# Start-up phase of a fused attention plus LoRA-FFN kernel: bias products, low-rank chain, weight placement and early instruction order reworked

A Trainium2 kernel in raw Bass, reviewed for correctness before it was run.

## The reference

~~~python
import numpy as np
import jax
import jax.numpy as jnp
def _softmax(x, axis=-1):
    return jax.nn.softmax(x, axis=axis)
def _gelu(x):
    return jax.nn.gelu(x, approximate=True)
def _silu(x):
    return jax.nn.silu(x)
def _sigmoid(x):
    return jax.nn.sigmoid(x)
def _layernorm(x, axis=-1, eps=1e-05):
    m = jnp.mean(x, axis=axis, keepdims=True)
    v = jnp.var(x, axis=axis, keepdims=True)
    return (x - m) / jnp.sqrt(v + eps)
def _scatter_add(tgt, idx, src, axis=0):
    return tgt.at[idx].add(src)
def _segment_sum(src, seg, n):
    return jax.ops.segment_sum(src, seg, n)
kernel_name = 'mk_prb_d1_jaxref_r4_43d43f'
def setup_inputs(seed: int=0):
    np.random.seed(seed)
    _w = jnp.asarray
    def _L0_attn_setup():
        import jax, jax.numpy as jnp
        import numpy as np
        DIM = 256
        B, S = (4, 1024)
        key = jax.random.key(seed)
        ks = jax.random.split(key, 7)
        s = 1.0 / np.sqrt(DIM)
        return {'x': jax.random.normal(ks[0], (B, S, DIM), dtype=jnp.float32), 'wq': jax.random.uniform(ks[1], (DIM, DIM), minval=-s, maxval=s, dtype=jnp.float32), 'bq': jax.random.uniform(ks[2], (DIM,), minval=-s, maxval=s, dtype=jnp.float32), 'wk': jax.random.uniform(ks[3], (DIM, DIM), minval=-s, maxval=s, dtype=jnp.float32), 'bk': jax.random.uniform(ks[4], (DIM,), minval=-s, maxval=s, dtype=jnp.float32), 'wv': jax.random.uniform(ks[5], (DIM, DIM), minval=-s, maxval=s, dtype=jnp.float32), 'bv': jax.random.uniform(ks[6], (DIM,), minval=-s, maxval=s, dtype=jnp.float32)}
    _L0_attn_in = _L0_attn_setup()
    def _L0_ffn_setup():
        import jax, jax.numpy as jnp
        import numpy as np
        ALPHA = 1.0
        key = jax.random.key(seed)
        ks = jax.random.split(key, 7)
        B, S, IN, OUT = (8, 2048, 256, 256)
        RANK, DDIM, UDIM = (4, 100, 50)
        return {'hidden_states': jax.random.normal(ks[0], (B, S, IN), dtype=jnp.float32), 'W': jax.random.normal(ks[1], (OUT, IN), dtype=jnp.float32) * 0.02, 'b': jax.random.normal(ks[2], (OUT,), dtype=jnp.float32) * 0.02, 'lora_down': jax.random.normal(ks[3], (RANK, DDIM), dtype=jnp.float32) * 0.1, 'lora_up': jax.random.normal(ks[4], (UDIM, RANK), dtype=jnp.float32) * 0.1, 'down_aux': jax.random.normal(ks[5], (DDIM, IN), dtype=jnp.float32) * 0.03, 'up_aux': jax.random.normal(ks[6], (OUT, UDIM), dtype=jnp.float32) * 0.03}
    _L0_ffn_in = _L0_ffn_setup()
    _d = {'L0_attn_x': _L0_attn_in['x'], 'L0_attn_wq': _L0_attn_in['wq'], 'L0_attn_bq': _L0_attn_in['bq'], 'L0_attn_wk': _L0_attn_in['wk'], 'L0_attn_bk': _L0_attn_in['bk'], 'L0_attn_wv': _L0_attn_in['wv'], 'L0_attn_bv': _L0_attn_in['bv'], 'L0_ffn_W': _L0_ffn_in['W'], 'L0_ffn_b': _L0_ffn_in['b'], 'L0_ffn_lora_down': _L0_ffn_in['lora_down'], 'L0_ffn_lora_up': _L0_ffn_in['lora_up'], 'L0_ffn_down_aux': _L0_ffn_in['down_aux'], 'L0_ffn_up_aux': _L0_ffn_in['up_aux']}
    _x0 = _d['L0_attn_x']
    _d['L0_attn_x'] = jax.random.normal(jax.random.fold_in(jax.random.key(seed), 1), (8, 1024, 256), dtype=_x0.dtype)
    del _x0
    return _d
def reference(L0_attn_x, L0_attn_wq, L0_attn_bq, L0_attn_wk, L0_attn_bk, L0_attn_wv, L0_attn_bv, L0_ffn_W, L0_ffn_b, L0_ffn_lora_down, L0_ffn_lora_up, L0_ffn_down_aux, L0_ffn_up_aux):
    def _L0_attn_ref(x, wq, bq, wk, bk, wv, bv):
        import jax, jax.numpy as jnp
        import numpy as np
        DIM = 256
        B, S = (4, 1024)
        scale = x.shape[-1] ** (-0.5)
        q = x @ wq.T + bq
        k = x @ wk.T + bk
        v = x @ wv.T + bv
        scores = jnp.einsum('bqd,bkd->bqk', q, k) * scale
        attn = jax.nn.softmax(scores, axis=-1)
        return jnp.einsum('bqk,bkd->bqd', attn, v)
    def _L0_ffn_ref(hidden_states, W, b, lora_down, lora_up, down_aux, up_aux):
        import jax, jax.numpy as jnp
        import numpy as np
        ALPHA = 1.0
        lilora_weight = up_aux @ (lora_up @ (lora_down @ down_aux))
        base = jnp.einsum('bsi,oi->bso', hidden_states, W) + b
        delta = jnp.einsum('bsi,oi->bso', hidden_states, lilora_weight)
        return base + ALPHA * delta
    x = L0_attn_x
    xn = _layernorm(x, axis=-1)
    x = x + _L0_attn_ref(xn, L0_attn_wq, L0_attn_bq, L0_attn_wk, L0_attn_bk, L0_attn_wv, L0_attn_bv) + _L0_ffn_ref(xn, L0_ffn_W, L0_ffn_b, L0_ffn_lora_down, L0_ffn_lora_up, L0_ffn_down_aux, L0_ffn_up_aux)
    return x
_drawn_inputs = setup_inputs
def setup_inputs(seed=0):
    import zlib
    import numpy as np
    out = dict(_drawn_inputs(seed))
    spreads = {}
    factors = {'L0_attn_wq': 4.408,
     'L0_attn_bq': 8.0,
     'L0_attn_wk': 4.331,
     'L0_attn_bk': 64.0,
     'L0_ffn_b': 2.923,
     'L0_ffn_lora_down': 2.965,
     'L0_ffn_lora_up': 3.319,
     'L0_ffn_down_aux': 3.093,
     'L0_ffn_up_aux': 3.071,
     'L0_attn_bv': 3.235}
    for name, (base, spread) in spreads.items():
        noise = np.random.default_rng([zlib.crc32(name.encode()), seed]).standard_normal(out[name].shape)
        drawn = base * np.exp(spread * noise) if base else spread * noise
        out[name] = jnp.asarray(drawn.astype(out[name].dtype))
    for name, factor in factors.items():
        out[name] = (out[name] * factor).astype(out[name].dtype)
    return out
~~~

## The kernel before

This version passed the check below.

Parts that the change does not touch are left out, as marked.

~~~python
import concourse.bass as bass
from concourse import mybir
from contextlib import ExitStack
def attention_plus_lora_ffn(
    nc: bass.Bass,
    x: bass.AP,
    x_t_in: bass.AP,
    wq: bass.AP,
    wk: bass.AP,
    wv_t: bass.AP,
    bv: bass.AP,
    ffn_w_t: bass.AP,
    ffn_b: bass.AP,
    down_aux: bass.AP,
    up_aux_t_in: bass.AP,
    small_in: bass.AP,
    out: bass.AP,
):
    f32 = mybir.dt.float32
    f32r = mybir.dt.float32r
    ALU = mybir.AluOpType
    ACT = mybir.ActivationFunctionType
    AXIS = mybir.AxisListType.X
    B, S, D = x.shape
    PT = 128
    BANK = 512
    TILES = S // PT
    DT = D // PT
    Q = BANK
    QT = Q // PT
    CHUNKS = S // Q
    RAW = 2
    HELD = TILES - RAW
    ORDER = (4, 5, 6, 7, 2, 3, 0, 1)
    PAIRS = TILES // 2
    ONES = 2
    LINE = 512
    V_ROW = D + 32
    BLOCK = 32
    QUADS = PT // BLOCK
    RANK = 4
    DDIM = down_aux.shape[0]
    UDIM = up_aux_t_in.shape[0]
    SMALL = small_in.shape[1]
    SCALE = float(D) ** -0.5
    EPS = 1e-5
    DMA = 16
    HALVES = [(h, d) for h in range(2) for d in range(DT)]
    NT = len(HALVES)
    NG = 2 * NT + TILES
    EARLY = 2
    STAGES = ((0, 2), (2, 4), (4, 8))
    x_v = x.rearrange("b (p n) d -> b p (n d)", n=TILES)
    x_t_v = x_t_in.rearrange("b (t p) k -> b p t k", p=PT)
    out_v = out.rearrange("b (p n) d -> b p n d", n=TILES)
    def rows(w):
        return w.rearrange("(t p) n -> p t n", p=PT)
    def row_for_all(v):
        return v.rearrange("(a n) -> a n", a=1).partition_broadcast(PT).rearrange("p a n -> p (a n)")
    ctx = ExitStack()
    with ctx:
        def sb(name, shape, dt=f32):
            return ctx.enter_context(nc.sbuf_tensor(name, shape, dt))
        def operand(name, shape):
            return ctx.enter_context(nc.sbuf_tensor(name, shape, f32r, align_bytes=LINE))
        def bank(name):
            return ctx.enter_context(nc.psum_tensor(name, [PT, BANK], f32))
        def sem(name):
            return ctx.enter_context(nc.semaphore(name))
        small = sb("small", [PT, SMALL])
        bq_col = small[:, 0:DT]
        bk_col = small[:, DT:2 * DT]
        lora_down_t = small[0:DDIM, 2 * DT:2 * DT + RANK]
        lora_up_t = small[0:RANK, 2 * DT + RANK:2 * DT + RANK + UDIM]
        bias_all = sb("bias_all", [PT, D])
        identity = sb("identity", [PT, PT])
        minus_half = sb("minus_half", [PT, TILES])
        minus_one = sb("minus_one", [PT, TILES])
        eps_all = sb("eps_all", [PT, TILES])
        a_hi = operand("a_hi", [PT, DT, D])
        a_lo = operand("a_lo", [PT, DT, D])
        vf_hi = operand("vf_hi", [PT, DT, 2 * D])
        vf_lo = operand("vf_lo", [PT, DT, 2 * D])
        e_row = sb("e_row", [PT, D])[:, :]
        b_parts = sb("b_parts", [PT, DT + 1])
        z_bias = b_parts[:, 0:DT]
        e_const = b_parts[:, DT:DT + 1]
        x_sb = [sb(f"x_sb{i}", [PT, TILES, D]) for i in range(2)]
        x_t = sb("x_t", [PT, DT, S])
        xn = x_t[:, :, :].rearrange("p t (n d) -> p (t n) d", d=D)
        prod = sb("prod", [PT, TILES, D])
        stat_rows = prod[:, :, :].rearrange("p (s n) d -> p s (n d)", s=2)
        base = [sb(f"base{i}", [PT, TILES, D]) for i in range(2)]
# ... lines 94 to 116 left out
        max_col = sb("max_col", [PT, Q // BLOCK])
        s = sb("s", [PT, TILES, Q])
        raw = sb("raw", [PT, RAW, Q])
        p_hi_sb = operand("p_hi", [PT, TILES, Q])
        p_lo_sb = operand("p_lo", [PT, TILES, Q])
        p_sum_inv = sb("p_sum_inv", [PT, 2])
        wk_sb, wq_sb, wv_t_sb, ffn_t_sb = (s[:, i, :].rearrange("p (t n) -> p t n", t=DT) for i in range(4))
        early = base[1]
        bv_all, ffn_b_all = (early[:, i, :] for i in range(2))
        up_aux_t = early[0:UDIM, 2, :]
        bq_wide = early[:, 3, :].rearrange("p (t n) -> p t n", t=DT)
        down_aux_sb = early[0:DDIM, 4, :]
        low_rank = early[0:RANK, 6, :]
        mid_rank = early[0:UDIM, 7, :]
        s_ps = [bank(f"s_ps{i}") for i in range(4)]
        o_ps = [bank(f"o_ps{i}") for i in range(2)]
        g_ps = [bank(f"g_ps{i}") for i in range(2)]
        x0_loaded = [sem(f"x0_loaded{j}") for j in range(4)]
        x_loaded = [sem(f"x_loaded{i}") for i in range(2)]
        x_t_loaded = sem("x_t_loaded")
        wk_loaded = sem("wk_loaded")
        wq_loaded = sem("wq_loaded")
        small_loaded = sem("small_loaded")
        lora_loaded = sem("lora_loaded")
        wv_loaded = sem("wv_loaded")
        ffn_loaded = sem("ffn_loaded")
        bias_loaded = sem("bias_loaded")
        stored = [sem(f"stored{c}") for c in range(CHUNKS)]
        last_stored = [sem(f"last_stored{i}") for i in range(QT)]
        zeroed = sem("zeroed")
        ones_made = sem("ones_made")
        identity_made = sem("identity_made")
        bq_spread = sem("bq_spread")
        bias_made = sem("bias_made")
        a_mm = sem("a_mm")
        e_row_mm = sem("e_row_mm")
        b_parts_mm = sem("b_parts_mm")
        low_rank_mm = sem("low_rank_mm")
        mid_rank_mm = sem("mid_rank_mm")
        delta_mm = sem("delta_mm")
        a_hi_made = sem("a_hi_made")
        a_lo_made = sem("a_lo_made")
        e_row_made = sem("e_row_made")
        b_parts_made = sem("b_parts_made")
        wv_hi_made = sem("wv_hi_made")
        wv_lo_made = sem("wv_lo_made")
        low_rank_made = sem("low_rank_made")
        mid_rank_made = sem("mid_rank_made")
        ffn_summed = sem("ffn_summed")
        ffn_hi_made = sem("ffn_hi_made")
        ffn_lo_made = sem("ffn_lo_made")
        stats_made = sem("stats_made")
        mean_var_made = sem("mean_var_made")
# ... lines 170 to 231 left out
        def pair(ap):
            return ap.rearrange("p (m n) -> p m n", m=2)
        TURN_BANKS = (g_ps[0], g_ps[1], g_ps[1], s_ps[3])
        FIRST_V_BANKS = (o_ps[0], g_ps[0], o_ps[0], o_ps[0])
        FIRST_Z_BANKS = (s_ps[0], s_ps[1], o_ps[1], o_ps[0])
        FIRST_FFN_BANKS = (o_ps[0], o_ps[1], o_ps[0], o_ps[1])
        RANK_BANK = s_ps[3]
        WARM = 24
        def group_bank(k):
            return g_ps[k % 2]
        def rstd_count(b):
            return len(STAGES) + b
        def stage_of(tile):
            return [first <= tile < end for first, end in STAGES].index(True)
        def prods(b):
            return PAIRS * (b + 1)
        def pair_of_columns(j):
            return slice(2 * j * PT, (2 * j + 2) * PT)
        LAST = CHUNKS * B - 1
        def score_bank(n):
            return (s_ps + g_ps + s_ps[0:RAW])[n]
        def sum_bank(b, t):
            if TILES * b + t < TILES * B - QT:
                return o_ps[t % 2]
            return (s_ps[0:2] + o_ps)[t % QT]
        def p_pair(g, parts, j):
            if g < LAST:
# ... lines 259 to 266 left out
        V_GROUPS = {0: (8, 9), 1: (10, 11), 2: (12, 13), 3: (14, 15)}
        FIRST_PLACES = [{0: (0, 1), 1: (2, 3), 2: (4, 5), 3: (6, 7)}, V_GROUPS]
        PLACES = [{1: (4, 5), 2: (6, 7)}, V_GROUPS]
# ... lines 270 to 273 left out
        def groups_begun(g, n):
            b, c = divmod(g, CHUNKS)
            count = groups(b, NG - 1) if b else 0
            for turn in range(c):
                for place in range(4):
                    count += len(groups_at(b, turn, place))
            return count + sum(k % 2 <= n % 2 for k in groups_at(b, c, 0))
        block = ctx.enter_context(nc.Block())
        @block.sync
        def _(sp):
            def load_first(j):
                n = TILES // 4
                sp.dma_start(x_sb[0][:, j * n:(j + 1) * n, :],
                             x_v[0, :, j * n * D:(j + 1) * n * D].rearrange("p (n d) -> p n d", d=D))\
                  .then_inc(x0_loaded[j], DMA)
            load_first(0)
            sp.dma_start(wk_sb, rows(wk)).then_inc(wk_loaded, DMA)
            load_first(1)
            sp.dma_start(wq_sb, rows(wq)).then_inc(wq_loaded, DMA)
            sp.dma_start(wv_t_sb, rows(wv_t)).then_inc(wv_loaded, DMA)
            load_first(2)
            load_first(3)
            sp.dma_start(ffn_t_sb, rows(ffn_w_t)).then_inc(ffn_loaded, DMA)
            sp.dma_start(down_aux_sb, down_aux).then_inc(lora_loaded, DMA)
            sp.dma_start(up_aux_t, up_aux_t_in).then_inc(lora_loaded, DMA)
            sp.dma_start(bv_all, row_for_all(bv)).then_inc(bias_loaded, DMA)
            sp.dma_start(ffn_b_all, row_for_all(ffn_b)).then_inc(bias_loaded, DMA)
            def load(b):
                if b > 1:
                    if b - 2 < EARLY:
                        sp.wait_ge(xn_made, PAIRS + TILES * (b - 2))
                        sp.wait_ge(first_xn_made, PAIRS)
                    else:
                        sp.wait_ge(stats_made, TILES * (b - 1))
                        sp.wait_ge(prod_made, prods(b - 2))
                    sp.wait_ge(x_bias_made, b - 1)
                sp.dma_start(x_sb[b % 2][:, :, :], x_v[b, :, :].rearrange("p (n d) -> p n d", d=D))\
                  .then_inc(x_loaded[b % 2], DMA)
            def load_t(b):
                if b == EARLY:
                    sp.wait_ge(group_mm, groups(EARLY - 1, NT - 1))
                    sp.wait_ge(prod_made, prods(EARLY - 1))
                else:
                    sp.wait_ge(xt_lo_made, 2 * (b - EARLY))
                sp.dma_start(x_t[:, :, :], x_t_v[b, :, :, :]).then_inc(x_t_loaded, DMA)
            def store(b, c):
                sp.wait_ge(out_made, TILES * b + QT * (c + 1))
                t = slice(QT * c, QT * (c + 1))
                sp.dma_start(out_v[b, :, t, :], base[b % 2][:, t, :]).then_inc(stored[c], DMA)
            load(1)
            load(2)
# ... lines 325 to 331 left out
            for t in range(TILES - QT, TILES):
                sp.wait_ge(out_made, TILES * (B - 1) + t + 1)
                sp.dma_start(out_v[B - 1, :, t, :], base[(B - 1) % 2][:, t, :]).then_inc(last_stored[t % QT], DMA)
            for c in range(CHUNKS):
                sp.wait_ge(stored[c], DMA * (B - (c == CHUNKS - 1)))
            for tile_stored in last_stored:
                sp.wait_ge(tile_stored, DMA)
        @block.gpsimd
        def _(pool):
            nc.gpsimd.memset(identity[:, :], 0.0).then_inc(zeroed, 1)
            nc.gpsimd.memset(minus_half[:, :], -0.5).then_inc(zeroed, 1)
            nc.gpsimd.memset(eps_all[:, :], EPS).then_inc(zeroed, 1)
            nc.gpsimd.memset(minus_one[:, :], -1.0).then_inc(zeroed, 1)
            pool.wait_ge(zeroed, 1)
            nc.gpsimd.affine_select(out=identity[:, :], in_=identity[:, :], compare_op=ALU.not_equal, fill=1.0,
                                    base=0, pattern=[[-1, PT]], channel_multiplier=1).then_inc(identity_made, 1)
            for v in v_hi:
                nc.gpsimd.memset(v[:, :, D:D + ONES].bitcast(f32), 1.0).then_inc(ones_made, 1)
            pool.wait_ge(zeroed, 4)
            def make_rstd(b, stage=0):
# ... lines 352 to 397 left out
            def make_raw_prod(b):
                pool.wait_ge(x_loaded[b % 2], DMA * ((b + 1) // 2))
                pool.wait_ge(x_t_normed, 2 * (b - EARLY + 1))
                for i in range(TILES // 2):
# ... lines 402 to 404 left out
            def make_e_raw(b):
                pool.wait_ge(e_sum_made, TILES * (b + 1))
                pool.wait_ge(e_row_sum_made, 1)
                wait(pool, e_made, b if b > EARLY else 0)
                nc.gpsimd.tensor_tensor(e_scaled[:, :], e_sum[:, :], rstd[b % 2], ALU.mult).then_inc(e_scaled_made, 1)
                nc.gpsimd.tensor_tensor(e_shift[:, :], shift_rstd[b % 2][:, :], e_row_sum[:, :].to_broadcast([PT, TILES]),
                                        ALU.mult).then_inc(e_shift_made, 1)
                pool.wait_ge(e_scaled_made, b - EARLY + 1)
                pool.wait_ge(e_shift_made, b - EARLY + 1)
                nc.gpsimd.tensor_tensor(e_raw[:, :], e_scaled[:, :], e_shift[:, :], ALU.add).then_inc(e_raw_made, 1)
            def norm_x_t(b, h):
                n = 2 * (b - EARLY) + h + 1
# ... lines 417 to 425 left out
            def make_xt_lo(b, h):
                pool.wait_ge(xt_hi_made, 2 * (b - EARLY) + h + 1)
                nc.gpsimd.tensor_tensor(xt_lo[b % 2][:, :, half(h)], x_t[:, :, half(h)],
                                        xt_hi[b % 2][:, :, half(h)].bitcast(f32), ALU.subtract)\
                  .then_inc(xt_lo_made, 1)
            def make_p_lo(g, pairs=PAIRS):
                for j in range(pairs):
                    pool.wait_ge(p_hi_made, PAIRS * g + j + 1)
                    nc.gpsimd.tensor_tensor(p_pair(g, p_lo_sb, j), s_pair(j), p_pair(g, p_hi_sb, j).bitcast(f32),
                                            ALU.subtract).then_inc(p_lo_made, 1)
            def shift_raw(g):
                pool.wait_ge(raw_made, RAW * (g + 1))
                pool.wait_ge(top_made, g + 1)
                wait(pool, p_lo_made, PAIRS * g)
                nc.gpsimd.tensor_tensor(s[:, 0:RAW, :], raw[:, :, :],
                                        top[:, :].unsqueeze(1).to_broadcast([PT, RAW, Q]), ALU.subtract)\
                  .then_inc(raw_shifted, 1)
            make_rstd(0, 0)
            make_rstd(0, 1)
            pool.wait_ge(e_row_made, 1)
            pool.wait_ge(first_xn_made, 2)
            make_first_prod(0, 0)
            make_first_prod(0, 1)
            make_rstd(0, 2)
            make_first_prod(0, 2)
            make_first_prod(0, 3)
            pool.wait_ge(bias_loaded, 2 * DMA)
            nc.gpsimd.tensor_tensor(bias_all[:, :], bv_all, ffn_b_all, ALU.add).then_inc(bias_made, 1)
            pool.wait_ge(bias_made, 1)
            make_x_bias(0)
            make_rstd(1)
            pool.wait_ge(ffn_hi_made, 1)
            nc.gpsimd.tensor_tensor(vf_lo[:, :, D:2 * D], ffn_t_sb, vf_hi[:, :, D:2 * D].bitcast(f32),
                                    ALU.subtract).then_inc(ffn_lo_made, 1)
            for j in range(PAIRS):
# ... lines 461 to 488 left out
                    make_xt_lo(b + 2, 0)
                    if b + 3 < B:
                        make_rstd(b + 3)
                    make_xt_lo(b + 2, 1)
        @block.scalar
        def _(act):
            act.dma_start(small[:, :], small_in).then_inc(small_loaded, DMA)
            def make_xn(n):
                act.wait_ge(shift_rstd_made, stage_of(n) + 1)
                nc.scalar.activation(xn[:, n, :], x_sb[0][:, n, :], ACT.Identity, bias=shift_rstd[0][:, n:n + 1],
                                     scale=rstd[0][:, n:n + 1]).then_inc(xn_made, 1)
            def turned_hi(j):
                act.wait_ge(turned_mm, j + 1)
                nc.scalar.activation(xt_hi[0][:, :, pair_of_columns(j)], two(TURN_BANKS[j][:, :]), ACT.Copy)\
                  .then_inc(turned_hi_made, 1)
            def first_v_hi(j):
                act.wait_ge(first_v_mm, j + 1)
                nc.scalar.activation(v_hi[0][:, 2 * j:2 * j + 2, 0:D], pair(FIRST_V_BANKS[j][:, :]), ACT.Copy)\
                  .then_inc(first_v_hi_made, 1)
            def make_z_hi(ps, h, d):
                return nc.scalar.activation(zt_hi[:, d, half(h)], ps[:, :], ACT.Identity, bias=z_bias[:, d:d + 1])
            def first_z_hi(k):
                act.wait_ge(first_z_mm, k + 1)
                make_z_hi(FIRST_Z_BANKS[k], *HALVES[k]).then_inc(first_z_hi_made, 1)
            def make_second_xn(n):
# ... lines 514 to 517 left out
                nc.scalar.activation(xn[:, n, :], x_sb[1][:, n, :], ACT.Identity, bias=shift_rstd[1][:, n:n + 1],
                                     scale=rstd[1][:, n:n + 1]).then_inc(xn_made, 1)
            def make_group_hi(b, k):
                act.wait_ge(group_mm, groups(b, k))
                ps = group_bank(k)
                if k < NT:
                    h, d = HALVES[k]
                    nc.scalar.activation(xt_hi[b % 2][:, d, half(h)], ps[:, :], ACT.Copy).then_inc(group_hi_made, 1)
                elif k < 2 * NT:
                    make_z_hi(ps, *HALVES[k - NT]).then_inc(group_hi_made, 1)
# ... lines 528 to 539 left out
            def make_e(b):
# ... lines 541 to 543 left out
                nc.scalar.activation(e[b % 2][:, :], e_raw[:, :] if b >= EARLY else e_sum[:, :], ACT.Identity,
                                     bias=e_const).then_inc(e_made, 1)
            def make_stat_cols(b, quads=range(QUADS)):
                act.wait_ge(rstd_made, rstd_count(b))
# ... lines 548 to 554 left out
            def make_xt_hi(b, h):
                act.wait_ge(x_t_normed, 2 * (b - EARLY) + h + 1)
                if h == 0:
                    wait(act, score_mm, TILES * CHUNKS * (b - 1))
                    wait(act, group_mm, groups(b - 2, NG - 1) if b > 2 else 0)
                nc.scalar.activation(xt_hi[b % 2][:, :, half(h)], x_t[:, :, half(h)], ACT.Copy)\
                  .then_inc(xt_hi_made, 1)
            def make_raw(g, n):
                act.wait_ge(tile_max_made, TILES * g + n + 1)
                wait(act, raw_shifted, g)
                nc.scalar.activation(raw[:, n, :], score_bank(n)[:, :], ACT.Copy).then_inc(raw_made, 1)
            def make_p(g, i):
                n = ORDER[i]
# ... lines 568 to 573 left out
            def make_p_hi(g, j):
                act.wait_ge(p_made, TILES * g + 2 * j + 2)
                if j == 0:
                    wait(act, pv_mm, QT * g if g < LAST else TILES * (B - 1))
                nc.scalar.activation(p_pair(g, p_hi_sb, j), s_pair(j), ACT.Copy).then_inc(p_hi_made, 1)
            def copy_first_ffn(j):
                act.wait_ge(first_ffn_mm, j + 1)
                nc.scalar.activation(base[1][:, 2 * j:2 * j + 2, :], pair(FIRST_FFN_BANKS[j][:, :]), ACT.Copy)\
                  .then_inc(first_ffn_copied, 1)
            make_xn(0)
            act.wait_ge(wv_loaded, DMA)
            nc.scalar.activation(vf_hi[:, :, 0:D], wv_t_sb, ACT.Copy).then_inc(wv_hi_made, 1)
            turned_hi(0)
            make_xn(2)
            turned_hi(1)
            act.wait_ge(a_mm, 1)
            nc.scalar.activation(a_hi[:, :, :], two(s_ps[2][:, :]), ACT.Copy, scale=SCALE).then_inc(a_hi_made, 1)
            first_v_hi(0)
            first_v_hi(1)
            act.wait_ge(low_rank_mm, 1)
            nc.scalar.activation(low_rank, RANK_BANK[0:RANK, 0:D], ACT.Copy).then_inc(low_rank_made, 1)
            make_xn(4)
            act.wait_ge(b_parts_made, 1)
            first_z_hi(0)
            make_xn(6)
            act.wait_ge(mid_rank_mm, 1)
            nc.scalar.activation(mid_rank, RANK_BANK[0:UDIM, D:2 * D], ACT.Copy).then_inc(mid_rank_made, 1)
            first_z_hi(1)
            turned_hi(2)
            turned_hi(3)
            make_e_sum(0, range(0, 4))
            first_v_hi(2)
            make_e_sum(0, range(4, TILES))
            make_e(0)
            act.wait_ge(ffn_summed, 1)
            nc.scalar.activation(vf_hi[:, :, D:2 * D], ffn_t_sb, ACT.Copy).then_inc(ffn_hi_made, 1)
            first_z_hi(2)
            make_raw(0, 0)
# ... lines 612 to 669 left out
                make_groups_hi(b, c, 3)
                if c == 0 and 0 < b < B - 1:
                    make_e_sum(b + 1, range(TILES))
                    make_e(b + 1)
        @block.vector
        def _(dve):
            dve.wait_ge(small_loaded, DMA)
            for o in range(DT):
                nc.vector.tensor_copy(bq_wide[:, o, :], bq_col[:, o:o + 1].to_broadcast([PT, PT]))\
                  .then_inc(bq_spread, 1)
            def make_stats(b, tiles):
                wait(dve, mean_var_made, TILES * b)
                for n in tiles:
                    nc.vector.bn_stats(stats[:, n, :], x_sb[b % 2][:, n, :]).then_inc(stats_made, 1)
            def make_mean_var(b, tiles=range(TILES)):
                dve.wait_ge(stats_made, TILES * b + tiles.stop)
# ... lines 686 to 688 left out
            def make_first_xn(n):
                dve.wait_ge(shift_rstd_made, stage_of(n) + 1)
                nc.vector.tensor_scalar(xn[:, n, :], x_sb[0][:, n, :], rstd[0][:, n:n + 1], shift_rstd[0][:, n:n + 1],
                                        ALU.mult, ALU.add).then_inc(first_xn_made, 1)
            def turned_lo(j):
                dve.wait_ge(turned_hi_made, j + 1)
                columns = pair_of_columns(j)
                nc.vector.tensor_tensor(xt_lo[0][:, :, columns], two(TURN_BANKS[j][:, :]),
                                        xt_hi[0][:, :, columns].bitcast(f32), ALU.subtract).then_inc(turned_lo_made, 1)
            def first_v_lo(j):
                dve.wait_ge(first_v_hi_made, j + 1)
# ... lines 700 to 729 left out
            def make_stat_row(b, i):
                dve.wait_ge(stat_cols_made, QUADS * QUADS * (b - EARLY + 1))
                dve.wait_ge(e_sum_made, TILES * b)
                nc.vector.transpose(stat_rows[:, i, :], stat_cols[:, i, :, :].rearrange("p n r -> p (n r)")
                                    .unsqueeze(2).to_broadcast([PT, S // BLOCK, BLOCK])).then_inc(stat_rows_made, 1)
            def make_tile_max(g, n):
                b = g // CHUNKS
# ... lines 737 to 789 left out
            def make_out(b, t):
# ... lines 791 to 797 left out
                nc.vector.scalar_tensor_tensor(base[b % 2][:, t, :], o[:, 0:D], p_sum_inv[:, i:i + 1],
                                               base[b % 2][:, t, :], ALU.mult, ALU.add).then_inc(out_made, 1)
            for j in range(2):
                dve.wait_ge(x0_loaded[j], DMA)
                make_stats(0, range(2 * j, 2 * j + 2))
                make_mean_var(0, range(2 * j, 2 * j + 2))
            make_first_xn(1)
            dve.wait_ge(e_row_mm, 1)
            nc.vector.tensor_scalar(e_row, s_ps[3][:, 0:D], SCALE, None, ALU.mult).then_inc(e_row_made, 1)
            make_first_xn(3)
            dve.wait_ge(wv_hi_made, 1)
            nc.vector.tensor_tensor(vf_lo[:, :, 0:D], wv_t_sb, vf_hi[:, :, 0:D].bitcast(f32), ALU.subtract)\
              .then_inc(wv_lo_made, 1)
            turned_lo(0)
            dve.wait_ge(b_parts_mm, 1)
            nc.vector.tensor_scalar(b_parts[:, :], o_ps[1][:, 0:DT + 1], SCALE, None, ALU.mult)\
              .then_inc(b_parts_made, 1)
            dve.wait_ge(x0_loaded[2], DMA)
            make_stats(0, range(4, 6))
            turned_lo(1)
            dve.wait_ge(x0_loaded[3], DMA)
            make_stats(0, range(6, TILES))
            make_mean_var(0, range(4, TILES))
            dve.wait_ge(a_hi_made, 1)
            nc.vector.scalar_tensor_tensor(a_lo[:, :, :].rearrange("p t n -> p (t n)"), s_ps[2][:, :], SCALE,
                                           a_hi[:, :, :].rearrange("p t n -> p (t n)").bitcast(f32),
                                           ALU.mult, ALU.subtract).then_inc(a_lo_made, 1)
            first_v_lo(0)
            first_v_lo(1)
            make_first_xn(5)
            make_first_xn(7)
            first_z_lo(0)
            dve.wait_ge(x_loaded[1], DMA)
            make_stats(1, range(0, 2))
            first_z_lo(1)
            turned_lo(2)
            turned_lo(3)
            dve.wait_ge(ffn_loaded, DMA)
            dve.wait_ge(delta_mm, 1)
            nc.vector.tensor_tensor(ffn_t_sb, two(o_ps[1][:, :]), ffn_t_sb, ALU.add).then_inc(ffn_summed, 1)
            make_stats(1, range(2, TILES))
            first_v_lo(2)
            make_mean_var(1)
            make_tile_max(0, 0)
            make_tile_max(0, 1)
            first_z_lo(2)
            first_z_lo(3)
            for n in range(2, TILES):
                make_tile_max(0, n)
                if n == 5:
                    dve.wait_ge(x_loaded[0], DMA)
                if n in (5, 6):
                    make_stats(2, range(n - 5, n - 4))
            make_max_t(0)
            make_block_max(0)
# ... lines 853 to 856 left out
            for i in range(HELD):
                shift(0, i)
            make_stats(2, range(2, 5))
            first_v_lo(3)
            for g in range(LAST):
# ... lines 862 to 901 left out
                if c == 1 and b + 3 < B:
                    dve.wait_ge(x_loaded[(b + 3) % 2], DMA * ((b + 4) // 2))
                    make_stats(b + 3, range(TILES // 2))
                make_out(b, c * QT + 2)
# ... lines 906 to 914 left out
                if g == 0:
                    nc.vector.tensor_reduce(e_row_sum[:, :], e_row, AXIS, ALU.add).then_inc(e_row_sum_made, 1)
                    make_stat_row(2, 0)
                    make_stat_row(2, 1)
            for t in range(TILES - QT, TILES):
                make_out(B - 1, t)
        @block.tensor
        def _(pe):
            def split_products(ps, left_hi, left_lo, right_hi, right_lo):
                for d in range(DT):
                    nc.tensor.matmul(ps, left_hi(d), right_hi(d), start=(d == 0), stop=False)
                    nc.tensor.matmul(ps, left_hi(d), right_lo(d), start=False, stop=False)
                    mm = nc.tensor.matmul(ps, left_lo(d), right_hi(d), start=False, stop=(d == DT - 1))
                return mm
            def turn(j):
                pe.wait_ge(xn_made, j + 1)
                pe.wait_ge(first_xn_made, j + 1)
                if j == 2:
                    pe.wait_ge(turned_lo_made, 2)
                elif j == 3:
                    pe.wait_ge(mid_rank_made, 1)
                for d in range(DT):
                    for m in range(2):
                        mm = nc.tensor.transpose(TURN_BANKS[j][:, (2 * d + m) * PT:(2 * d + m + 1) * PT],
                                                 xn[:, 2 * j + m, d * PT:(d + 1) * PT], identity[:, :])
                mm.then_inc(turned_mm, 1)
            def first_tokens(ps, j, right):
                for m in range(2):
                    t = slice((2 * j + m) * PT, (2 * j + m + 1) * PT)
                    mm = split_products(ps[:, m * D:(m + 1) * D], lambda d: xt_hi[0][:, d, t], lambda d: xt_lo[0][:, d, t],
                                        lambda d: vf_hi[:, d, right], lambda d: vf_lo[:, d, right])
                return mm
            def first_v(j):
                pe.wait_ge(turned_lo_made, j + 1)
# ... lines 949 to 976 left out
            def group(b, k, shifts=0):
# ... lines 978 to 996 left out
                else:
                    n = k - 2 * NT
                    t = slice(n * PT, (n + 1) * PT)
                    mm = split_products(ps[:, :], lambda d: xt_hi[i][:, d, t], lambda d: xt_lo[i][:, d, t],
                                        lambda d: vf_hi[:, d, :], lambda d: vf_lo[:, d, :])
                mm.then_inc(group_mm, 1)
            def groups_of_next(b, c, place):
                for k in groups_at(b, c, place):
# ... lines 1005 to 1043 left out
            def p_times_v(g, u):
# ... lines 1045 to 1053 left out
                for j in range(PAIRS):
                    if u == 0:
                        pe.wait_ge(p_lo_made, PAIRS * g + j + 1)
                    mm = add_pair(g, u, j)
                mm.then_inc(pv_mm, 1)
            def last_p_times_v():
                for j in range(PAIRS // 2):
# ... lines 1061 to 1069 left out
                for u in range(QT):
                    for j in range(PAIRS // 2, PAIRS):
                        if u == 0:
                            pe.wait_ge(last_p_lo_made, j)
                        mm = add_pair(LAST, u, j)
                    mm.then_inc(pv_mm, 1)
            pe.wait_ge(identity_made, 1)
            for _ in range(WARM):
                nc.tensor.transpose(s_ps[2][:, 0:PT], identity[:, :], identity[:, :])
            pe.wait_ge(bq_spread, DT)
            pe.wait_ge(wk_loaded, DMA)
            for o in range(DT):
                mm = nc.tensor.matmul(s_ps[3][:, 0:D], bq_wide[:, o, :], wk_sb[:, o, :],
                                      start=(o == 0), stop=(o == DT - 1))
            mm.then_inc(e_row_mm, 1)
            pe.wait_ge(small_loaded, DMA)
            for o in range(DT):
                nc.tensor.matmul(o_ps[1][:, DT:DT + 1], bq_wide[:, o, :], bk_col[:, o:o + 1],
                                 start=(o == 0), stop=(o == DT - 1))
            pe.wait_ge(wq_loaded, DMA)
            for d in range(DT):
                for o in range(DT):
                    mm = nc.tensor.matmul(o_ps[1][:, d:d + 1], wq_sb[:, o, d * PT:(d + 1) * PT],
                                          bk_col[:, o:o + 1], start=(o == 0), stop=(o == DT - 1))
            mm.then_inc(b_parts_mm, 1)
            turn(0)
            def make_a(d):
                for o in range(DT):
                    mm = nc.tensor.matmul(s_ps[2][:, d * D:(d + 1) * D], wk_sb[:, o, d * PT:(d + 1) * PT], wq_sb[:, o, :],
                                          start=(o == 0), stop=(o == DT - 1))
                return mm
            make_a(0)
            turn(1)
            make_a(1).then_inc(a_mm, 1)
            first_v(0)
            first_v(1)
            pe.wait_ge(lora_loaded, 2 * DMA)
            pe.wait_ge(e_row_made, 1)
            nc.tensor.matmul(RANK_BANK[0:RANK, 0:D], lora_down_t, down_aux_sb,
                             start=True, stop=True).then_inc(low_rank_mm, 1)
            first_z(0)
            pe.wait_ge(low_rank_made, 1)
            nc.tensor.matmul(RANK_BANK[0:UDIM, D:2 * D], lora_up_t, low_rank,
                             start=True, stop=True).then_inc(mid_rank_mm, 1)
            first_z(1)
            turn(2)
            turn(3)
            pe.wait_ge(b_parts_made, 1)
            for d in range(DT):
                mm = nc.tensor.matmul(o_ps[1][:, d * D:(d + 1) * D], mid_rank[:, d * PT:(d + 1) * PT], up_aux_t,
                                      start=True, stop=True)
            mm.then_inc(delta_mm, 1)
            scores(0, 0)
            first_v(2)
            scores(0, 1)
            first_z(2)
            first_z(3)
            for n in range(2, TILES):
                scores(0, n)
# ... lines 1129 to 1136 left out
                        groups_of_next(b, c, 0)
                for u in range(QT):
                    p_times_v(g, u)
                    if u > 0:
                        groups_of_next(b, c, u)
            last_p_times_v()
_INS = ["L0_attn_x", "L0_attn_wq", "L0_attn_wk", "L0_attn_wv", "L0_attn_bv", "L0_ffn_W", "L0_ffn_b",
        "L0_ffn_down_aux", "L0_ffn_up_aux"]
_TRANSPOSED = ("L0_attn_wv", "L0_ffn_W", "L0_ffn_up_aux")
def kernel(**inputs):
    import numpy as _np
    import concourse.bacc as _bacc
    from concourse import mybir as _mybir
    from concourse.bass_utils import run_bass_kernel_spmd as _run
    nc = _bacc.Bacc("TRN2", target_bir_lowering=False, num_devices=1)
    arrays, args = {}, []
    def give(name, a):
        arrays[name] = a
        args.append(nc.dram_tensor(name, a.shape, _mybir.dt.from_np(a.dtype), kind="ExternalInput").ap())
    for name in _INS:
        a = _np.ascontiguousarray(inputs[name].T if name in _TRANSPOSED else inputs[name])
        give(f"in_{name}", a)
        if name == "L0_attn_x":
            t = a.reshape(a.shape[0], 128, -1, a.shape[2]).transpose(0, 3, 2, 1)
            give("in_x_t", _np.ascontiguousarray(t.reshape(a.shape[0], a.shape[2], a.shape[1])))
    columns = [_np.asarray(inputs[n]).reshape(-1, 128).T for n in ("L0_attn_bq", "L0_attn_bk")]
    columns += [_np.asarray(inputs[n]).T for n in ("L0_ffn_lora_down", "L0_ffn_lora_up")]
    small = _np.zeros((128, sum(c.shape[1] for c in columns)), dtype=_np.float32)
    at = 0
    for c in columns:
        small[0:c.shape[0], at:at + c.shape[1]] = c
        at += c.shape[1]
    give("in_small", small)
    shape = tuple(inputs["L0_attn_x"].shape)
    args.append(nc.dram_tensor("out_0", shape, _mybir.dt.float32, kind="ExternalOutput").ap())
    attention_plus_lora_ffn(nc, *args)
    r = _run(nc, [arrays], core_ids=[0])
    return r.results[0]["out_0"]
~~~

## The change

The change shortens the start-up before the first score tiles. The key bias rides as an extra column of `wk`, so one matmul group gives both `e_row` and `e_const`. The query-side bias `z_bias` moves off TensorE to a GpSimd multiply and a ScalarE accumulation over a transposed `wq`. The LoRA product is re-associated so that the first of its two small matmuls runs during warm-up and the second before `make_a(0)`, and the packed `small` input is split so that each consumer waits only for the data it needs.

~~~diff
--- before.py
+++ after.py
@@ -5,16 +5,19 @@
     nc: bass.Bass,
     x: bass.AP,
     x_t_in: bass.AP,
     wq: bass.AP,
-    wk: bass.AP,
+    wq_t: bass.AP,
+    wk_bk: bass.AP,
     wv_t: bass.AP,
+    bk: bass.AP,
     bv: bass.AP,
     ffn_w_t: bass.AP,
     ffn_b: bass.AP,
     down_aux: bass.AP,
     up_aux_t_in: bass.AP,
-    small_in: bass.AP,
+    bq_in: bass.AP,
+    lora_in: bass.AP,
     out: bass.AP,
 ):
     f32 = mybir.dt.float32
     f32r = mybir.dt.float32r
@@ -40,9 +43,9 @@
     QUADS = PT // BLOCK
     RANK = 4
     DDIM = down_aux.shape[0]
     UDIM = up_aux_t_in.shape[0]
-    SMALL = small_in.shape[1]
+    K_ROW = wk_bk.shape[1]
     SCALE = float(D) ** -0.5
     EPS = 1e-5
     DMA = 16
     HALVES = [(h, d) for h in range(2) for d in range(DT)]
@@ -66,13 +69,12 @@
         def bank(name):
             return ctx.enter_context(nc.psum_tensor(name, [PT, BANK], f32))
         def sem(name):
             return ctx.enter_context(nc.semaphore(name))
-        small = sb("small", [PT, SMALL])
-        bq_col = small[:, 0:DT]
-        bk_col = small[:, DT:2 * DT]
-        lora_down_t = small[0:DDIM, 2 * DT:2 * DT + RANK]
-        lora_up_t = small[0:RANK, 2 * DT + RANK:2 * DT + RANK + UDIM]
+        bq_col = sb("bq_col", [PT, DT])
+        lora = sb("lora", [RANK, DDIM + UDIM])
+        lora_down = lora[:, 0:DDIM]
+        lora_up_t = lora[:, DDIM:DDIM + UDIM]
         bias_all = sb("bias_all", [PT, D])
         identity = sb("identity", [PT, PT])
         minus_half = sb("minus_half", [PT, TILES])
         minus_one = sb("minus_one", [PT, TILES])
@@ -80,12 +82,12 @@
         a_hi = operand("a_hi", [PT, DT, D])
         a_lo = operand("a_lo", [PT, DT, D])
         vf_hi = operand("vf_hi", [PT, DT, 2 * D])
         vf_lo = operand("vf_lo", [PT, DT, 2 * D])
-        e_row = sb("e_row", [PT, D])[:, :]
-        b_parts = sb("b_parts", [PT, DT + 1])
-        z_bias = b_parts[:, 0:DT]
-        e_const = b_parts[:, DT:DT + 1]
+        e_parts = sb("e_parts", [PT, K_ROW])
+        e_row = e_parts[:, 0:D]
+        e_const = e_parts[:, D:D + 1]
+        z_bias = sb("z_bias", [PT, DT])
         x_sb = [sb(f"x_sb{i}", [PT, TILES, D]) for i in range(2)]
         x_t = sb("x_t", [PT, DT, S])
         xn = x_t[:, :, :].rearrange("p t (n d) -> p (t n) d", d=D)
         prod = sb("prod", [PT, TILES, D])
@@ -119,15 +121,17 @@
         raw = sb("raw", [PT, RAW, Q])
         p_hi_sb = operand("p_hi", [PT, TILES, Q])
         p_lo_sb = operand("p_lo", [PT, TILES, Q])
         p_sum_inv = sb("p_sum_inv", [PT, 2])
-        wk_sb, wq_sb, wv_t_sb, ffn_t_sb = (s[:, i, :].rearrange("p (t n) -> p t n", t=DT) for i in range(4))
+        wq_t_sb, wq_sb, wv_t_sb, ffn_t_sb = (s[:, i, :].rearrange("p (t n) -> p t n", t=DT) for i in range(4))
+        wk_sb = s[:, 4:6, :].rearrange("p t n -> p (t n)")[:, 0:DT * K_ROW].rearrange("p (t n) -> p t n", t=DT)
         early = base[1]
         bv_all, ffn_b_all = (early[:, i, :] for i in range(2))
         up_aux_t = early[0:UDIM, 2, :]
         bq_wide = early[:, 3, :].rearrange("p (t n) -> p t n", t=DT)
         down_aux_sb = early[0:DDIM, 4, :]
-        low_rank = early[0:RANK, 6, :]
+        bk_all = early[:, 5, :]
+        rank_t = early[0:DDIM, 6, 0:UDIM]
         mid_rank = early[0:UDIM, 7, :]
         s_ps = [bank(f"s_ps{i}") for i in range(4)]
         o_ps = [bank(f"o_ps{i}") for i in range(2)]
         g_ps = [bank(f"g_ps{i}") for i in range(2)]
@@ -135,10 +139,13 @@
         x_loaded = [sem(f"x_loaded{i}") for i in range(2)]
         x_t_loaded = sem("x_t_loaded")
         wk_loaded = sem("wk_loaded")
         wq_loaded = sem("wq_loaded")
-        small_loaded = sem("small_loaded")
+        bq_loaded = sem("bq_loaded")
         lora_loaded = sem("lora_loaded")
+        down_aux_loaded = sem("down_aux_loaded")
+        up_aux_loaded = sem("up_aux_loaded")
+        wq_t_loaded = sem("wq_t_loaded")
         wv_loaded = sem("wv_loaded")
         ffn_loaded = sem("ffn_loaded")
         bias_loaded = sem("bias_loaded")
         stored = [sem(f"stored{c}") for c in range(CHUNKS)]
@@ -149,19 +156,19 @@
         bq_spread = sem("bq_spread")
         bias_made = sem("bias_made")
         a_mm = sem("a_mm")
         e_row_mm = sem("e_row_mm")
-        b_parts_mm = sem("b_parts_mm")
-        low_rank_mm = sem("low_rank_mm")
+        rank_mm = sem("rank_mm")
         mid_rank_mm = sem("mid_rank_mm")
         delta_mm = sem("delta_mm")
         a_hi_made = sem("a_hi_made")
         a_lo_made = sem("a_lo_made")
         e_row_made = sem("e_row_made")
-        b_parts_made = sem("b_parts_made")
+        wq_bk_made = sem("wq_bk_made")
+        z_bias_made = sem("z_bias_made")
         wv_hi_made = sem("wv_hi_made")
         wv_lo_made = sem("wv_lo_made")
-        low_rank_made = sem("low_rank_made")
+        rank_made = sem("rank_made")
         mid_rank_made = sem("mid_rank_made")
         ffn_summed = sem("ffn_summed")
         ffn_hi_made = sem("ffn_hi_made")
         ffn_lo_made = sem("ffn_lo_made")
@@ -234,10 +241,9 @@
         TURN_BANKS = (g_ps[0], g_ps[1], g_ps[1], s_ps[3])
         FIRST_V_BANKS = (o_ps[0], g_ps[0], o_ps[0], o_ps[0])
         FIRST_Z_BANKS = (s_ps[0], s_ps[1], o_ps[1], o_ps[0])
         FIRST_FFN_BANKS = (o_ps[0], o_ps[1], o_ps[0], o_ps[1])
-        RANK_BANK = s_ps[3]
-        WARM = 24
+        WARM, WARM_ON = 18, 5
         def group_bank(k):
             return g_ps[k % 2]
         def rstd_count(b):
             return len(STAGES) + b
@@ -286,17 +292,19 @@
                 sp.dma_start(x_sb[0][:, j * n:(j + 1) * n, :],
                              x_v[0, :, j * n * D:(j + 1) * n * D].rearrange("p (n d) -> p n d", d=D))\
                   .then_inc(x0_loaded[j], DMA)
             load_first(0)
-            sp.dma_start(wk_sb, rows(wk)).then_inc(wk_loaded, DMA)
+            sp.dma_start(wk_sb, rows(wk_bk)).then_inc(wk_loaded, DMA)
             load_first(1)
+            sp.dma_start(down_aux_sb, down_aux).then_inc(down_aux_loaded, DMA)
             sp.dma_start(wq_sb, rows(wq)).then_inc(wq_loaded, DMA)
             sp.dma_start(wv_t_sb, rows(wv_t)).then_inc(wv_loaded, DMA)
             load_first(2)
             load_first(3)
+            sp.dma_start(wq_t_sb, rows(wq_t)).then_inc(wq_t_loaded, DMA)
+            sp.dma_start(bk_all, row_for_all(bk)).then_inc(wq_t_loaded, DMA)
+            sp.dma_start(up_aux_t, up_aux_t_in).then_inc(up_aux_loaded, DMA)
             sp.dma_start(ffn_t_sb, rows(ffn_w_t)).then_inc(ffn_loaded, DMA)
-            sp.dma_start(down_aux_sb, down_aux).then_inc(lora_loaded, DMA)
-            sp.dma_start(up_aux_t, up_aux_t_in).then_inc(lora_loaded, DMA)
             sp.dma_start(bv_all, row_for_all(bv)).then_inc(bias_loaded, DMA)
             sp.dma_start(ffn_b_all, row_for_all(ffn_b)).then_inc(bias_loaded, DMA)
             def load(b):
                 if b > 1:
@@ -445,8 +453,11 @@
             pool.wait_ge(e_row_made, 1)
             pool.wait_ge(first_xn_made, 2)
             make_first_prod(0, 0)
             make_first_prod(0, 1)
+            pool.wait_ge(wq_t_loaded, 2 * DMA)
+            nc.gpsimd.tensor_tensor(wq_t_sb, wq_t_sb, bk_all.unsqueeze(1).to_broadcast([PT, DT, D]), ALU.mult)\
+              .then_inc(wq_bk_made, 1)
             make_rstd(0, 2)
             make_first_prod(0, 2)
             make_first_prod(0, 3)
             pool.wait_ge(bias_loaded, 2 * DMA)
@@ -491,9 +502,10 @@
                         make_rstd(b + 3)
                     make_xt_lo(b + 2, 1)
         @block.scalar
         def _(act):
-            act.dma_start(small[:, :], small_in).then_inc(small_loaded, DMA)
+            act.dma_start(bq_col[:, :], bq_in).then_inc(bq_loaded, DMA)
+            act.dma_start(lora[:, :], lora_in).then_inc(lora_loaded, DMA)
             def make_xn(n):
                 act.wait_ge(shift_rstd_made, stage_of(n) + 1)
                 nc.scalar.activation(xn[:, n, :], x_sb[0][:, n, :], ACT.Identity, bias=shift_rstd[0][:, n:n + 1],
                                      scale=rstd[0][:, n:n + 1]).then_inc(xn_made, 1)
@@ -579,26 +591,34 @@
             def copy_first_ffn(j):
                 act.wait_ge(first_ffn_mm, j + 1)
                 nc.scalar.activation(base[1][:, 2 * j:2 * j + 2, :], pair(FIRST_FFN_BANKS[j][:, :]), ACT.Copy)\
                   .then_inc(first_ffn_copied, 1)
+            act.wait_ge(bq_loaded, DMA)
+            for o in range(DT):
+                nc.scalar.activation(bq_wide[:, o, :], bq_col[:, o:o + 1].to_broadcast([PT, PT]), ACT.Copy)\
+                  .then_inc(bq_spread, 1)
+            act.wait_ge(rank_mm, 1)
+            nc.scalar.activation(rank_t, o_ps[1][0:DDIM, 0:UDIM], ACT.Copy).then_inc(rank_made, 1)
             make_xn(0)
+            act.wait_ge(mid_rank_mm, 1)
+            nc.scalar.activation(mid_rank, o_ps[1][0:UDIM, D:2 * D], ACT.Copy).then_inc(mid_rank_made, 1)
             act.wait_ge(wv_loaded, DMA)
             nc.scalar.activation(vf_hi[:, :, 0:D], wv_t_sb, ACT.Copy).then_inc(wv_hi_made, 1)
+            make_xn(2)
             turned_hi(0)
-            make_xn(2)
             turned_hi(1)
             act.wait_ge(a_mm, 1)
             nc.scalar.activation(a_hi[:, :, :], two(s_ps[2][:, :]), ACT.Copy, scale=SCALE).then_inc(a_hi_made, 1)
             first_v_hi(0)
+            act.wait_ge(wq_bk_made, 1)
+            for d in range(DT):
+                nc.scalar.activation(wq_t_sb[:, d, :], wq_t_sb[:, d, :], ACT.Copy, scale=SCALE,
+                                     accum_out=z_bias[:, d:d + 1]).then_inc(z_bias_made, 1)
             first_v_hi(1)
-            act.wait_ge(low_rank_mm, 1)
-            nc.scalar.activation(low_rank, RANK_BANK[0:RANK, 0:D], ACT.Copy).then_inc(low_rank_made, 1)
             make_xn(4)
-            act.wait_ge(b_parts_made, 1)
+            act.wait_ge(z_bias_made, DT)
             first_z_hi(0)
             make_xn(6)
-            act.wait_ge(mid_rank_mm, 1)
-            nc.scalar.activation(mid_rank, RANK_BANK[0:UDIM, D:2 * D], ACT.Copy).then_inc(mid_rank_made, 1)
             first_z_hi(1)
             turned_hi(2)
             turned_hi(3)
             make_e_sum(0, range(0, 4))
@@ -672,12 +692,8 @@
                     make_e_sum(b + 1, range(TILES))
                     make_e(b + 1)
         @block.vector
         def _(dve):
-            dve.wait_ge(small_loaded, DMA)
-            for o in range(DT):
-                nc.vector.tensor_copy(bq_wide[:, o, :], bq_col[:, o:o + 1].to_broadcast([PT, PT]))\
-                  .then_inc(bq_spread, 1)
             def make_stats(b, tiles):
                 wait(dve, mean_var_made, TILES * b)
                 for n in tiles:
                     nc.vector.bn_stats(stats[:, n, :], x_sb[b % 2][:, n, :]).then_inc(stats_made, 1)
@@ -802,17 +818,14 @@
                 make_stats(0, range(2 * j, 2 * j + 2))
                 make_mean_var(0, range(2 * j, 2 * j + 2))
             make_first_xn(1)
             dve.wait_ge(e_row_mm, 1)
-            nc.vector.tensor_scalar(e_row, s_ps[3][:, 0:D], SCALE, None, ALU.mult).then_inc(e_row_made, 1)
+            nc.vector.tensor_scalar(e_parts[:, :], s_ps[3][:, 0:K_ROW], SCALE, None, ALU.mult).then_inc(e_row_made, 1)
             make_first_xn(3)
             dve.wait_ge(wv_hi_made, 1)
             nc.vector.tensor_tensor(vf_lo[:, :, 0:D], wv_t_sb, vf_hi[:, :, 0:D].bitcast(f32), ALU.subtract)\
               .then_inc(wv_lo_made, 1)
             turned_lo(0)
-            dve.wait_ge(b_parts_mm, 1)
-            nc.vector.tensor_scalar(b_parts[:, :], o_ps[1][:, 0:DT + 1], SCALE, None, ALU.mult)\
-              .then_inc(b_parts_made, 1)
             dve.wait_ge(x0_loaded[2], DMA)
             make_stats(0, range(4, 6))
             turned_lo(1)
             dve.wait_ge(x0_loaded[3], DMA)
@@ -826,18 +839,18 @@
             first_v_lo(1)
             make_first_xn(5)
             make_first_xn(7)
             first_z_lo(0)
-            dve.wait_ge(x_loaded[1], DMA)
-            make_stats(1, range(0, 2))
             first_z_lo(1)
             turned_lo(2)
             turned_lo(3)
             dve.wait_ge(ffn_loaded, DMA)
             dve.wait_ge(delta_mm, 1)
             nc.vector.tensor_tensor(ffn_t_sb, two(o_ps[1][:, :]), ffn_t_sb, ALU.add).then_inc(ffn_summed, 1)
-            make_stats(1, range(2, TILES))
+            dve.wait_ge(x_loaded[1], DMA)
+            make_stats(1, range(0, 4))
             first_v_lo(2)
+            make_stats(1, range(4, TILES))
             make_mean_var(1)
             make_tile_max(0, 0)
             make_tile_max(0, 1)
             first_z_lo(2)
@@ -931,9 +944,9 @@
                 pe.wait_ge(first_xn_made, j + 1)
                 if j == 2:
                     pe.wait_ge(turned_lo_made, 2)
                 elif j == 3:
-                    pe.wait_ge(mid_rank_made, 1)
+                    pe.wait_ge(e_row_made, 1)
                 for d in range(DT):
                     for m in range(2):
                         mm = nc.tensor.transpose(TURN_BANKS[j][:, (2 * d + m) * PT:(2 * d + m + 1) * PT],
                                                  xn[:, 2 * j + m, d * PT:(d + 1) * PT], identity[:, :])
@@ -1072,54 +1085,48 @@
                         if u == 0:
                             pe.wait_ge(last_p_lo_made, j)
                         mm = add_pair(LAST, u, j)
                     mm.then_inc(pv_mm, 1)
+            def turn_identity(times):
+                for _ in range(times):
+                    nc.tensor.transpose(s_ps[2][:, 0:PT], identity[:, :], identity[:, :])
             pe.wait_ge(identity_made, 1)
-            for _ in range(WARM):
-                nc.tensor.transpose(s_ps[2][:, 0:PT], identity[:, :], identity[:, :])
+            turn_identity(WARM)
+            pe.wait_ge(lora_loaded, DMA)
+            nc.tensor.matmul(o_ps[1][0:DDIM, 0:UDIM], lora_down, lora_up_t, start=True, stop=True).then_inc(rank_mm, 1)
+            turn_identity(WARM_ON)
             pe.wait_ge(bq_spread, DT)
             pe.wait_ge(wk_loaded, DMA)
             for o in range(DT):
-                mm = nc.tensor.matmul(s_ps[3][:, 0:D], bq_wide[:, o, :], wk_sb[:, o, :],
+                mm = nc.tensor.matmul(s_ps[3][:, 0:K_ROW], bq_wide[:, o, :], wk_sb[:, o, :],
                                       start=(o == 0), stop=(o == DT - 1))
             mm.then_inc(e_row_mm, 1)
-            pe.wait_ge(small_loaded, DMA)
-            for o in range(DT):
-                nc.tensor.matmul(o_ps[1][:, DT:DT + 1], bq_wide[:, o, :], bk_col[:, o:o + 1],
-                                 start=(o == 0), stop=(o == DT - 1))
-            pe.wait_ge(wq_loaded, DMA)
-            for d in range(DT):
-                for o in range(DT):
-                    mm = nc.tensor.matmul(o_ps[1][:, d:d + 1], wq_sb[:, o, d * PT:(d + 1) * PT],
-                                          bk_col[:, o:o + 1], start=(o == 0), stop=(o == DT - 1))
-            mm.then_inc(b_parts_mm, 1)
-            turn(0)
+            pe.wait_ge(down_aux_loaded, DMA)
+            pe.wait_ge(rank_made, 1)
+            nc.tensor.matmul(o_ps[1][0:UDIM, D:2 * D], rank_t, down_aux_sb,
+                             start=True, stop=True).then_inc(mid_rank_mm, 1)
             def make_a(d):
                 for o in range(DT):
                     mm = nc.tensor.matmul(s_ps[2][:, d * D:(d + 1) * D], wk_sb[:, o, d * PT:(d + 1) * PT], wq_sb[:, o, :],
                                           start=(o == 0), stop=(o == DT - 1))
                 return mm
+            pe.wait_ge(wq_loaded, DMA)
             make_a(0)
+            turn(0)
+            make_a(1).then_inc(a_mm, 1)
             turn(1)
-            make_a(1).then_inc(a_mm, 1)
             first_v(0)
             first_v(1)
-            pe.wait_ge(lora_loaded, 2 * DMA)
-            pe.wait_ge(e_row_made, 1)
-            nc.tensor.matmul(RANK_BANK[0:RANK, 0:D], lora_down_t, down_aux_sb,
-                             start=True, stop=True).then_inc(low_rank_mm, 1)
             first_z(0)
-            pe.wait_ge(low_rank_made, 1)
-            nc.tensor.matmul(RANK_BANK[0:UDIM, D:2 * D], lora_up_t, low_rank,
-                             start=True, stop=True).then_inc(mid_rank_mm, 1)
             first_z(1)
-            turn(2)
-            turn(3)
-            pe.wait_ge(b_parts_made, 1)
+            pe.wait_ge(up_aux_loaded, DMA)
+            pe.wait_ge(mid_rank_made, 1)
             for d in range(DT):
                 mm = nc.tensor.matmul(o_ps[1][:, d * D:(d + 1) * D], mid_rank[:, d * PT:(d + 1) * PT], up_aux_t,
                                       start=True, stop=True)
             mm.then_inc(delta_mm, 1)
+            turn(2)
+            turn(3)
             scores(0, 0)
             first_v(2)
             scores(0, 1)
             first_z(2)
@@ -1139,11 +1146,11 @@
                     p_times_v(g, u)
                     if u > 0:
                         groups_of_next(b, c, u)
             last_p_times_v()
-_INS = ["L0_attn_x", "L0_attn_wq", "L0_attn_wk", "L0_attn_wv", "L0_attn_bv", "L0_ffn_W", "L0_ffn_b",
-        "L0_ffn_down_aux", "L0_ffn_up_aux"]
-_TRANSPOSED = ("L0_attn_wv", "L0_ffn_W", "L0_ffn_up_aux")
+_INS = ["L0_attn_x", "L0_attn_wq", "L0_attn_wq_t", "L0_attn_wk", "L0_attn_wv", "L0_attn_bk", "L0_attn_bv", "L0_ffn_W",
+        "L0_ffn_b", "L0_ffn_down_aux", "L0_ffn_up_aux"]
+_TRANSPOSED = ("L0_attn_wq_t", "L0_attn_wv", "L0_ffn_W", "L0_ffn_up_aux")
 def kernel(**inputs):
     import numpy as _np
     import concourse.bacc as _bacc
     from concourse import mybir as _mybir
@@ -1153,21 +1160,20 @@
     def give(name, a):
         arrays[name] = a
         args.append(nc.dram_tensor(name, a.shape, _mybir.dt.from_np(a.dtype), kind="ExternalInput").ap())
     for name in _INS:
-        a = _np.ascontiguousarray(inputs[name].T if name in _TRANSPOSED else inputs[name])
+        a = _np.asarray(inputs["L0_attn_wq" if name == "L0_attn_wq_t" else name])
+        a = _np.ascontiguousarray(a.T if name in _TRANSPOSED else a)
+        if name == "L0_attn_wk":
+            bk = _np.asarray(inputs["L0_attn_bk"]).reshape(-1, 1)
+            a = _np.ascontiguousarray(_np.concatenate([a, bk, _np.zeros_like(bk)], axis=1))
         give(f"in_{name}", a)
         if name == "L0_attn_x":
             t = a.reshape(a.shape[0], 128, -1, a.shape[2]).transpose(0, 3, 2, 1)
             give("in_x_t", _np.ascontiguousarray(t.reshape(a.shape[0], a.shape[2], a.shape[1])))
-    columns = [_np.asarray(inputs[n]).reshape(-1, 128).T for n in ("L0_attn_bq", "L0_attn_bk")]
-    columns += [_np.asarray(inputs[n]).T for n in ("L0_ffn_lora_down", "L0_ffn_lora_up")]
-    small = _np.zeros((128, sum(c.shape[1] for c in columns)), dtype=_np.float32)
-    at = 0
-    for c in columns:
-        small[0:c.shape[0], at:at + c.shape[1]] = c
-        at += c.shape[1]
-    give("in_small", small)
+    give("in_bq", _np.ascontiguousarray(_np.asarray(inputs["L0_attn_bq"]).reshape(-1, 128).T))
+    give("in_lora", _np.ascontiguousarray(_np.concatenate([_np.asarray(inputs["L0_ffn_lora_down"]),
+                                                           _np.asarray(inputs["L0_ffn_lora_up"]).T], axis=1)))
     shape = tuple(inputs["L0_attn_x"].shape)
     args.append(nc.dram_tensor("out_0", shape, _mybir.dt.float32, kind="ExternalOutput").ap())
     attention_plus_lora_ffn(nc, *args)
     r = _run(nc, [arrays], core_ids=[0])
~~~

## The check

The check is the build for the chip, then a run in the instruction-level simulator with its race detector on. The run must end, and the outputs must be finite and agree with the reference within bounds. The ways it can end:

A. it passes
B. a data race: two accesses to the same memory (SBUF, PSUM or DRAM) that nothing orders, a PSUM bank conflict among them
C. a semaphore race: a wait that different increments can meet, or an increment or clear that is not ordered with a wait and can change what the wait sees
D. deadlock or hang: instructions wait on each other for ever, whether the build finds the cycle, the simulator stops, or the run times out
E. NaN or inf turns up in an output or on the way
F. wrong values: finite, but they differ from the reference by more than the check allows
G. a read of memory that was never written or still holds another tile's data, or an access out of bounds
H. the build refuses the kernel: no space, an operand or instruction that the hardware rules do not allow, or a check of the builder such as low-precision accumulation
I. the chip stops the program with an error

## The review, before the run

**PSUM bank `o_ps[1]`** has the most new traffic.
- The rank matmul writes `[0:100, 0:50]`. ScalarE reads it after `rank_mm`.
- The next write, `[0:50, D:2*D]`, comes after `pe.wait_ge(rank_made, 1)`.
- ScalarE reads that after `mid_rank_mm`. The delta matmuls then wait for `mid_rank_made`.
- VectorE reads delta after `delta_mm`. The next user is `first_z(2)`. Its body is not shown, but the sequence delta, `ffn_summed`, `first_z(2)` is unchanged.
- Every matmul here has `start=True, stop=True`, so clearing a bank's written bits loses no open sum.

**Other banks.**
- `s_ps[3]` holds `[:, 0:258]`, within 512 columns. It is read into `e_parts`, and `turn(3)` now waits for `e_row_made`, which matches that reader.
- `s_ps[2]` takes warm-up transposes that nobody reads, then `make_a(0)` and `make_a(1)` as two closed groups. `turn(0)` between them writes `g_ps[0]`.
- `turn(2)` keeps its wait for `turned_lo_made` 2 on `g_ps[1]`.

**SBUF aliases in `s`.**
- `wk_sb` needs 2·258 = 516 of the 1024 elements in `s[:, 4:6]`. VectorE `shift(0, 0)` and `shift(0, 1)` overwrite them later. VectorE has by then waited for `a_hi_made`, which follows `a_mm` and so follows every read of `wk_sb`.
- `wq_t_sb` is `s[:, 0]`: one DMA, then GpSimd at `wq_t_loaded` 32, then ScalarE at `wq_bk_made`. Pool's `shift_raw` overwrites it after `raw_made`. ScalarE raises that only after its own `act.wait_ge(z_bias_made, DT)`.

**SBUF aliases in `base[1]`.**
- `bk_all` takes slot 5, which the shown aliases left free. Its reader finishes before `wq_bk_made`, and ScalarE waits for that before `copy_first_ffn`.
- Slots 3, 4, 6 and 7 are last read by PE, ahead of `first_ffn_mm`.

**Lost waits.** ScalarE used to wait for `b_parts_made`, which also covered `e_const`.
- `e_const` is now written with `e_row_made`. `make_e(0)` follows the e-sum over products that GpSimd makes after `pool.wait_ge(e_row_made, 1)`.
- A second path runs from VectorE's later `make_first_xn(3)` through `turn(1)` to `turned_hi(1)`.
- `z_bias` is written by ScalarE, which waits for its two increments. VectorE's low part follows `first_z_hi_made`.

**Deadlock.**
- PE issues the rank matmul before it waits for `bq_spread`. ScalarE spreads `bq` before it waits for `rank_mm`.
- ScalarE waits for `mid_rank_mm` after `make_xn(0)`. PE needs only `rank_made`, the spread and DMAs by then.
- ScalarE's wait for `wq_bk_made` depends on Pool's first two products. They need xn tiles 0–3, and ScalarE makes its share, `make_xn(0)` and `make_xn(2)`, earlier.
- Pool's `make_rstd(0, 2)` precedes `make_xn(4)` without a cycle.
- Batch 1 stats are split 0–4 and 4–8, so `stats_made` still reaches 16 before `make_mean_var(1)`.

**Algebra.**
- `lora_down.T @ lora_up_t` is `(up·down).T`, [100, 50]. As lhsT against `down_aux` it gives [50, 256], the old `mid_rank`.
- Column 256 of `wk_bk` gives `bq·bk`; column 257 gives zero.
- `wq_t_sb[p, t, n] = wq[n, 128t+p]`, times `bk[n]`, summed over n, is `(wq.T bk)[128t+p]`. The ScalarE activation-table page of the Trainium skill says that the accumulator sums the function's results, so SCALE is included.
- Its contribution to the scores is constant over keys and cancels in softmax.

**Host side.** The `_INS` order, with `in_x_t` after x, then `in_bq` and `in_lora`, matches the signature. `wq_t` is in `_TRANSPOSED`.

**Least trust.** SBUF space comes first. The visible and inferred tiles fill most of the usable partition. `lora` reserves 600 bytes per partition, so 512-byte alignment may add about 0.5–1 KiB. My estimate leaves more than that. Hidden helpers that rely on a removed wait come second; every shown path closes.

Chances: A 86%, B 4%, C 1%, D 2%, E 1%, F 2%, G 1%, H 3%, I 0%.
Forecast: A

## The result

The version passed the check. It also gave the right result on a Trainium2 chip.

## Why

**Result.** The version passed the simulator check and gave the right result on a Trainium2 chip. The slips below are readings of the code, not run.

**PSUM bank `o_ps[1]`.**
- Three products now follow one another in this bank, and each step has its own handshake.
- The rank matmul increments `rank_mm`. ScalarE copies `o_ps[1][0:DDIM, 0:UDIM]` and increments `rank_made`.
- TensorE then passes `pe.wait_ge(rank_made, 1)` before it writes `o_ps[1][0:UDIM, D:2 * D]`.
- After ScalarE's second copy, `pe.wait_ge(mid_rank_made, 1)` opens the bank to the delta matmuls.
- Disjoint columns would not protect this bank, because a collision is judged by bank and quadrant. Each wait also guards the operand, `rank_t` or `mid_rank`.

**Instruction order between TensorE and ScalarE.**
- On ScalarE, `act.wait_ge(mid_rank_mm, 1)` stands after `make_xn(0)` and before `make_xn(2)`.
- On TensorE, the mid-rank matmul now stands before `make_a(0)`, `turn(0)` and `turn(1)`. It needs only DMAs, GpSimd's `identity_made`, `bq_spread` and `rank_made`, and ScalarE provides the last two before that wait.
- Suppose the matmul had stayed at its old place behind `first_z(0)`. TensorE would stop earlier, in `turn(1)`, at `pe.wait_ge(xn_made, j + 1)` with value 2. The second increment comes from `make_xn(2)`, which stands behind ScalarE's wait. Both engines would then wait for ever.

**Bank `s_ps[3]`.**
- The low-rank products left this bank, so its last reader before `turn(3)` is the VectorE instruction that fills `e_parts`.
- The wait in `turn` was changed to `pe.wait_ge(e_row_made, 1)` to match. The old `mid_rank_made` now signals a read of `o_ps[1]` and would say nothing directly about `s_ps[3]`.

**`z_bias`.**
- The two DMAs for `wq_t_sb` and `bk_all` share `wq_t_loaded`, and GpSimd waits for `2 * DMA`, so both have landed.
- ScalarE waits for `wq_bk_made`. It then writes two columns through `accum_out`, with one increment each.
- It waits on its own engine with `act.wait_ge(z_bias_made, DT)` before `first_z_hi(0)` uses them as bias. The VectorE page of the Trainium skill reports that a ScalarE accumulator output used as the next instruction's scale, with no semaphore between, was read stale.
- `z_bias` has no earlier write in the shown lines. Had the accumulator added to that memory, it would have read memory that was never written, which is one of the ways the check can fail. The pass speaks against it.

**Reused SBUF.**
- `wk_sb` takes 516 of the 1024 elements of `s[:, 4:6]`. Its last readers are the `make_a` matmuls. VectorE reaches `shift` only after `dve.wait_ge(a_hi_made, 1)`, which lies behind `a_mm`.
- `bk_all` sits in slot 5 of `base[1]`, unused by the old aliases. ScalarE has waited for `wq_bk_made` before `copy_first_ffn` writes there.

**Numbers.**
- `lora_down` as stationary operand against `lora_up_t` gives `(up · down)` transposed, [100, 50]. Against `down_aux_sb` that gives the same `mid_rank` as before, up to rounding.
- Column 256 of `wk_bk` adds `bq · bk` to the `e_row` product.

**Not settled.** In exact arithmetic `z_bias` adds the same amount to every key of a query, and `e_const` the same amount to every score. Both cancel in the softmax. A right output therefore does not prove their values, such as whether `SCALE` is inside the accumulated sum. Several waits in the omitted bodies, such as that of `first_z`, cannot be checked here.

## On a chip

The check's race detector covers PSUM bank conflicts, but a simulator pass is not a run at the chip's own timing. The Trainium skill's PSUM page says that two engines on one PSUM bank and quadrant at once raise an error and can damage data. Here the chip run gave the right result, and the code's handshakes on `o_ps[1]` and `s_ps[3]` explain why the shown uses of these two banks should not depend on timing. How well `accum_out` agrees between simulator and chip for `z_bias` is not shown, because that value largely cancels in the output.

## The review in hindsight

The forecast was right. The deciding steps were the walk through `o_ps[1]` one handshake at a time and the deadlock trace: "PE needs only `rank_made`, the spread and DMAs by then." That sentence, which leaves the earlier wait for GpSimd's `identity_made` unsaid, closes a place where the moved matmul could have locked TensorE and ScalarE together. The change of the `turn(3)` wait was also matched to the right reader.

Two points were thin. The review wrote "Its contribution to the scores is constant over keys and cancels in softmax" about `z_bias`, but did not draw the consequence that the check can hardly see a wrong finite value there. It also did not say the same of `e_const`.

On space, it gave `lora` as 600 bytes and left the total to an estimate it did not print. The shown allocations give the growth, though not the total or the space left. `small`, `e_row` and `b_parts` held 232 + 1024 + 12 bytes per partition, while `bq_col`, `lora`, `e_parts` and `z_bias` hold 8 + 600 + 1032 + 8. The growth is 380 bytes before any padding.

## What to carry to other kernels

When a product moves to another PSUM bank, find every wait that used its semaphore to protect the old bank, check that the bank's new last access is covered, and check what else that wait was guarding. When a matmul moves within one engine's stream, place its waiter and everything queued behind that waiter in code order, and check that the matmul comes before anything that needs those later instructions. When a changed term cancels in the output, a passing comparison says little about its value, so check the term itself by hand.
